# A change to a kernel

A Trainium2 kernel in raw Bass. Each change is traced through the code before it is run; then its result is given, and at the end why.

## The inputs

From the reference program:

~~~python
kernel_name = 'mk_conv_preact_d1_conv_nhwc512_r2_c3d0ce'
_drawn_inputs = setup_inputs
def setup_inputs(seed: int=0):
    np.random.seed(seed)
    _w = jnp.asarray
    def _rec_inputs():
        import jax
        import jax.numpy as jnp
        _gk = jax.random.key(seed)
        x = -0.0003957 + 1 * jax.random.normal(jax.random.fold_in(_gk, 1), (8, 56, 56, 256), jnp.float32)
        return x
    x = _rec_inputs()
    def _L0_conv_setup():
        import jax, jax.numpy as jnp
        import numpy as np
        DIM = 256
        HEADS = 8
        HEAD_DIM = DIM // HEADS
        N_WIN = 7
        TOPK = 4
        SCALE = DIM ** (-0.5)
        def _grid2seq(t, rs):
            B, C, H, W = t.shape
            rh, rw = (H // rs[0], W // rs[1])
            t = t.reshape(B, HEADS, HEAD_DIM, rh, rs[0], rw, rs[1])
            t = t.transpose(0, 1, 3, 5, 4, 6, 2)
            return (t.reshape(B, HEADS, rh * rw, rs[0] * rs[1], HEAD_DIM), rh, rw)
        def _seq2grid(t, rh, rw, rs):
            B, m, nreg, _, d = t.shape
            t = t.reshape(B, m, rh, rw, rs[0], rs[1], d)
            t = t.transpose(0, 1, 6, 2, 4, 3, 5)
            return t.reshape(B, m * d, rh * rs[0], rw * rs[1])
        key = jax.random.key(seed)
        ks = jax.random.split(key, 7)
        B, H, W = (8, 56, 56)
        x = jax.random.normal(ks[0], (B, H, W, DIM), dtype=jnp.float32)
        qkv_w = jax.random.normal(ks[1], (3 * DIM, DIM), dtype=jnp.float32) * DIM ** (-0.5)
        qkv_b = jnp.zeros((3 * DIM,), dtype=jnp.float32)
        lepe_w = jax.random.normal(ks[2], (DIM, 1, 3, 3), dtype=jnp.float32) * 0.1
        lepe_b = jnp.zeros((DIM,), dtype=jnp.float32)
        out_w = jax.random.normal(ks[3], (DIM, DIM), dtype=jnp.float32) * DIM ** (-0.5)
        out_b = jnp.zeros((DIM,), dtype=jnp.float32)
        return {'x': x, 'qkv_w': qkv_w, 'qkv_b': qkv_b, 'lepe_w': lepe_w, 'lepe_b': lepe_b, 'out_w': out_w, 'out_b': out_b}
    _L0_conv_all = _L0_conv_setup()
    _L0_conv_in = {k: v for k, v in _L0_conv_all.items() if k in ('qkv_w', 'qkv_b', 'lepe_w', 'lepe_b', 'out_w', 'out_b')}
    del _L0_conv_all
    return {'x': x, 'L0_conv_qkv_w': _L0_conv_in['qkv_w'], 'L0_conv_qkv_b': _L0_conv_in['qkv_b'], 'L0_conv_lepe_w': _L0_conv_in['lepe_w'], 'L0_conv_lepe_b': _L0_conv_in['lepe_b'], 'L0_conv_out_w': _L0_conv_in['out_w'], 'L0_conv_out_b': _L0_conv_in['out_b']}
def setup_inputs(seed=0):
    import zlib
    import numpy as np
    out = dict(_drawn_inputs(seed))
    spreads = {'L0_conv_qkv_b': (0.0, 0.1), 'L0_conv_lepe_b': (0.0, 0.1), 'L0_conv_out_b': (0.0, 0.1)}
    factors = {}
    for name, (base, spread) in spreads.items():
        noise = np.random.default_rng([zlib.crc32(name.encode()), seed]).standard_normal(out[name].shape)
        drawn = base * np.exp(spread * noise) if base else spread * noise
        out[name] = jnp.asarray(drawn.astype(out[name].dtype))
    for name, factor in factors.items():
        out[name] = (out[name] * factor).astype(out[name].dtype)
    return out
~~~

## The kernel

This version passes the check below.

~~~python
from contextlib import ExitStack
import concourse.bass as bass
from concourse import mybir
F32 = mybir.dt.float32
U32 = mybir.dt.uint32
I32 = mybir.dt.int32
ALU = mybir.AluOpType
ACT = mybir.ActivationFunctionType
AX = mybir.AxisListType
P = 128
NB, H, W, C = 8, 56, 56, 256
HEADS, HD = 8, 32
NWIN, TOPK = 7, 4
RS = H // NWIN
RT = RS * RS
NREG = NWIN * NWIN
ROW = RS * W
TOK = H * W
KC = C // P
HG = P // HD
PAIRS = HEADS // 2
KEYS = TOPK * RT
CH = KEYS // P
TT = 2 * W
NT = ROW // TT
PADW = W + 2
GROUP = C // 32
EPS = 1e-5
SCALE = C ** -0.5
TAPS = 9
IDX_BITS = 6
BY_DMA = (0, 1, 3)
BY_POOL = 2
SLOT = (0, 1, 0, 1, 0, 1, 2)
BACK = (3, 3, 2, 2, 2, 2, 7)
START = 2 * PAIRS + 1
def attention_kernel(nc, x, w_qkv, w_out, b_qkv, b_out, w_tap, b_tap, ident_d, group_d, out):
    x_rows = x.rearrange("g (j p) c -> g p j c", p=TT)
    out_rows = out.rearrange("g (j p) c -> g p j c", p=TT)
    x_img = x.rearrange("(b r) (j p) c -> b p (r j) c", b=NB, p=TT)
    with ExitStack() as ctx:
        def sb(name, shape, dt=F32):
            return ctx.enter_context(nc.sbuf_tensor(name, shape, dt))
        def sem(name):
            return ctx.enter_context(nc.semaphore(name))
        wqkv = sb("wqkv", [P, KC, 3 * C])
        wout = sb("wout", [P, KC, C])
        bqkv = sb("bqkv", [P, 3 * KC])
        bq_scaled = sb("bq_scaled", [P, KC])
        bout = sb("bout", [TT, C])
        taps = sb("taps", [P, KC, TAPS])
        btap = sb("btap", [P, KC])
        ident = sb("ident", [P, P])
        group = sb("group", [P, P])
        x_tok = sb("x_tok", [P, NWIN * NT * C])
        x_in = x_tok[0:TT, :].rearrange("p (t c) -> p t c", c=C)
        v_pad = x_tok[:, 0:KC * PADW * PADW].rearrange("p (k r c) -> p k r c", k=KC, r=PADW)
        xn = sb("xn", [P, KC, TOK])
        k_all = sb("k_all", [P, KC, TOK])
        v_tok = sb("v_tok", [RT, NREG, C])
        lepe = sb("lepe", [P, KC, TOK])
        q_blocks = sb("q_blocks", [P, KC, NWIN, HG, RT])
        o_row = sb("o_row", [P, KC, ROW])
        resid = sb("resid", [TT, NT, C])
        probs = sb("probs", [P, PAIRS, KEYS])
        v_row = probs[:, :, :].rearrange("p a b -> p (a b)")[:, 0:KC * ROW].rearrange("p (k t) -> p k t", k=KC)
        probs_t = sb("probs_t", [P, CH, HEADS * RT])
        k_sel = sb("k_sel", [P, len(set(SLOT)), KC, KEYS])
        v_sel = sb("v_sel", [P, len(set(SLOT)), CH, C])
        neg_max = sb("neg_max", [P, PAIRS])
        denom = sb("denom", [P, PAIRS])
        rdenom = sb("rdenom", [P, PAIRS])
        stats = sb("stats", [P, KC, NWIN, 6])
        mv = sb("mv", [P, KC, 2])
        dev = sb("dev", [P, KC])
        var2 = sb("var2", [P, KC])
        rstd = sb("rstd", [P, KC])
        neg_half = sb("neg_half", [P, KC])
        shift = sb("shift", [P, KC])
        x_sum = sb("x_sum", [P, KC, NREG])
        qk_mean = sb("qk_mean", [P, 2 * KC, NREG])
        affinity = sb("affinity", [NREG, NREG])
        top = sb("top", [NREG, 8])
        top_idx = sb("top_idx", [NREG, 8], U32)
        packed_idx = sb("packed_idx", [NREG, TOPK], I32)
        idx_row = sb("idx_row", [1, NREG], I32)
        bank = [ctx.enter_context(nc.psum_tensor(f"bank{i}", [P, 512], F32)) for i in range(8)]
        weights_in, x_in_done, idx_in = sem("weights_in"), sem("x_in_done"), sem("idx_in")
        v_sel_done = sem("v_sel_done")
        v_sel_in = [sem(f"v_sel_in{i}") for i in range(len(set(SLOT)))]
        resid_in, out_stored = sem("resid_in"), sem("out_stored")
        dve_self = sem("dve_self")
        setup_done, zeros_done = sem("setup_done"), sem("zeros_done")
        x_turned, x_evac, stats_done, mean_done, mean_taken, var_done = map(
            sem, ("x_turned", "x_evac", "stats_done", "mean_done", "mean_taken", "var_done"))
        var_ready, scale_ready, row_normed, region_sums = map(sem, ("var_ready", "scale_ready", "row_normed", "region_sums"))
        var_eps, rstd_ready = sem("var_eps"), sem("rstd_ready")
        v_proj, k_proj, v_evac, k_evac, v_turned, v_tok_evac, pad_clear, pad_evac = map(
            sem, ("v_proj", "k_proj", "v_evac", "k_evac", "v_turned", "v_tok_evac", "pad_clear", "pad_evac"))
        means_proj, means_evac, affinity_done, top_done, lepe_done = map(
            sem, ("means_proj", "means_evac", "affinity_done", "top_done", "lepe_done"))
        q_proj, q_evac_act, q_evac_dve = sem("q_proj"), sem("q_evac_act"), sem("q_evac_dve")
        k_sel_done, scores_done, max_done, exp_done, probs_done = map(
            sem, ("k_sel_done", "scores_done", "max_done", "exp_done", "probs_done"))
        probs_turned, probs_t_evac, attn_done, o_row_done, out_proj, out_evac, resid_ready = map(
            sem, ("probs_turned", "probs_t_evac", "attn_done", "o_row_done", "out_proj", "out_evac", "resid_ready"))
        def by_region(flat):
            return flat.rearrange("p (g r c) -> p r g c", g=NWIN, r=RS)
        def by_image(flat):
            return flat.rearrange("p (r g c) -> p r g c", r=RS, g=NWIN)
        def q_block(s, k, h):
            return q_blocks[s, k, :, h, :].rearrange("p g (r c) -> p r g c", r=RS)
        def slot_uses(g, rc):
            return g * SLOT.count(SLOT[rc]) + SLOT[:rc + 1].count(SLOT[rc])
        def before(r, rc):
            return r - BACK[rc] + 1
        N_WEIGHTS = 8
        def chosen(eng, rr, rc):
            word = eng.value_load(idx_row[0:1, bass.ds(rr * NWIN + rc, 1)])
            return [nc.s_assert_within((word >> (IDX_BITS * j)) & (2 ** IDX_BITS - 1), 0, NREG - 1,
                                       skip_runtime_bounds_check_because="max_index gives one of the 49 regions")
                    for j in range(TOPK)]
        def wait_alone(eng, semaphore, value):
            eng.wait_ge(semaphore, value)
            eng.wait_ge(weights_in, 16 * N_WEIGHTS)
        block = ctx.enter_context(nc.Block())
        @block.sync
        def _(sp):
            sp.dma_start(x_in, x_img[0]).then_inc(x_in_done, 16)
            sp.dma_start(ident[:], ident_d).then_inc(weights_in, 16)
            sp.dma_start(group[:], group_d).then_inc(weights_in, 16)
            sp.dma_start(wqkv[:], w_qkv.rearrange("(k p) o -> p k o", p=P)).then_inc(weights_in, 16)
            sp.dma_start(bqkv[:], b_qkv).then_inc(weights_in, 16)
            sp.dma_start(taps[:], w_tap).then_inc(weights_in, 16)
            sp.dma_start(btap[:], b_tap).then_inc(weights_in, 16)
            sp.dma_start(wout[:], w_out.rearrange("(k p) o -> p k o", p=P)).then_inc(weights_in, 16)
            sp.dma_start(bout[:], b_out).then_inc(weights_in, 16)
            sp.sem_inc(out_stored, START)
            def store_row(g):
                sp.wait_ge(out_evac, START + 2 * g + 2)
                sp.dma_start(out_rows[g], resid[:]).then_inc(out_stored, 16)
            def regions(b, rr, first):
                g = b * NWIN + rr
                for rc in range(NWIN):
                    r = g * NWIN + rc
                    reg = chosen(sp, rr, rc)
                    wait_alone(sp, attn_done, START + before(r, rc))
                    for j in BY_DMA:
                        half = RT * (j % 2)
                        sp.dma_start(v_sel[half:half + RT, SLOT[rc], j // 2, :],
                                     v_tok[:, bass.ds(reg[j], 1), :]).then_inc(v_sel_in[SLOT[rc]], 16)
                    if rc == 2 and not first:
                        store_row(g - 1)
                    if rc == 4:
                        sp.wait_ge(out_stored, START + 16 * g)
                        sp.dma_start(resid[:], x_rows[g]).then_inc(resid_in, 16)
            def image(b, last):
                sp.wait_ge(top_done, b + 1)
                sp.dma_start(idx_row[:], packed_idx[:, 0:1]).then_inc(idx_in, 16)
                wait_alone(sp, idx_in, 16 * (b + 1))
                wait_alone(sp, v_tok_evac, START + 4 * NWIN * (b + 1))
                regions(b, 0, True)
                if not last:
                    sp.wait_ge(lepe_done, NWIN * (b + 1))
                    sp.dma_start(x_in, x_img[b + 1]).then_inc(x_in_done, 16)
                with sp.Fori(1, NWIN) as rr:
                    regions(b, rr, False)
                store_row(b * NWIN + NWIN - 1)
            with sp.Fori(0, NB - 1) as b:
                image(b, False)
            image(NB - 1, True)
            sp.wait_ge(out_stored, START + 16 * NB * NWIN)
        @block.gpsimd
        def _(pool):
            pool.memset(neg_half[:], -0.5).then_inc(zeros_done, 1)
            pool.memset(q_blocks[:, :, :, :, :], 0.0).then_inc(zeros_done, 1)
            def add_bias(g):
                pool.wait_ge(resid_in, 16 * (g + 1))
                pool.tensor_tensor(resid[:], resid[:], bout[:, :].unsqueeze(1).to_broadcast([TT, NT, C]),
                                   ALU.add).then_inc(resid_ready, 1)
            def gather_keys(r, rc, reg):
                pool.wait_ge(scores_done, START + PAIRS * before(r, rc))
                for j in range(TOPK):
                    last = pool.tensor_copy(k_sel[:, SLOT[rc], :, RT * j:RT * (j + 1)],
                                            k_all[:, :, bass.ds(reg[j] * RT, RT)])
                last.then_inc(k_sel_done, 1)
            def gather_values(r, rc, reg):
                pool.wait_ge(attn_done, START + before(r, rc))
                pool.tensor_copy(v_sel[0:RT, SLOT[rc], 1, :],
                                 v_tok[:, bass.ds(reg[BY_POOL], 1), :].rearrange("p n c -> p (n c)")
                                 ).then_inc(v_sel_done, 1)
            def regions(b, rr):
                g = b * NWIN + rr
                reg = None
                for rc in range(NWIN):
                    reg, reg_before = chosen(pool, rr, rc), reg
                    gather_keys(g * NWIN + rc, rc, reg)
                    if rc:
                        gather_values(g * NWIN + rc - 1, rc - 1, reg_before)
                gather_values(g * NWIN + NWIN - 1, NWIN - 1, reg)
                add_bias(g)
            pool.sem_inc(pad_evac, START)
            pool.wait_ge(weights_in, 16 * N_WEIGHTS)
            with pool.Fori(0, NB) as b:
                pool.wait_ge(zeros_done, 2)
                pool.wait_ge(var_eps, b + 1)
                pool.tensor_tensor(rstd[:], var2[:], neg_half[:], ALU.pow).then_inc(rstd_ready, 1)
                wait_alone(pool, x_turned, KC * NWIN * (b + 1))
                pool.memset(v_pad[:, :, 0:PADW:PADW - 1, :], 0.0).then_inc(pad_clear, 1)
                pool.memset(v_pad[:, :, 1:PADW - 1, 0:PADW:PADW - 1], 0.0).then_inc(pad_clear, 1)
                with pool.Fori(0, NWIN) as rr:
                    pool.wait_ge(v_evac, START + KC * (b * NWIN + rr + 1))
                    for k in range(KC):
                        last = pool.tensor_copy(
                            v_pad[:, k, bass.ds(rr * RS + 1, RS), 1:1 + W].rearrange("p r (g c) -> p r g c", g=NWIN),
                            by_region(v_row[:, k, :]))
                    last.then_inc(pad_evac, 1)
                pool.wait_ge(idx_in, 16 * (b + 1))
                wait_alone(pool, k_evac, START + KC * NWIN * (b + 1))
                with pool.Fori(0, NWIN) as rr:
                    regions(b, rr)
        @block.scalar
        def _(act):
            act.wait_ge(weights_in, 16 * N_WEIGHTS)
            act.wait_ge(setup_done, 1)
            for s in (x_evac, v_evac, k_evac, v_tok_evac, probs_t_evac):
                act.sem_inc(s, START)
            def q_evac(g, k):
                act.wait_ge(q_proj, KC * g + k + 1)
                for h in range(HG // 2):
                    s = slice(HD * h, HD * (h + 1))
                    last = act.activation(q_block(s, k, h), by_image(bank[7][s, 0:ROW]), ACT.Identity,
                                          bias=bq_scaled[s, k:k + 1], scale=SCALE)
                last.then_inc(q_evac_act, 1)
            def probs_t_out(r, k):
                act.wait_ge(probs_turned, KC * r + k + 1)
                if k == 0:
                    act.wait_ge(attn_done, START + r)
                act.copy(probs_t[:, k, :], bank[4 + k][:, :]).then_inc(probs_t_evac, 1)
            def exp(r, p):
                act.wait_ge(max_done, PAIRS * r + p + 1)
                act.activation(probs[:, p, :], bank[p][:, 0:KEYS], ACT.Exp, bias=neg_max[:, p:p + 1],
                               accum_out=denom[:, p:p + 1]).then_inc(exp_done, 1)
            def regions(b, rr, last):
                g = b * NWIN + rr
                for rc in range(NWIN):
                    r = g * NWIN + rc
                    more = not (last and rc == NWIN - 1)
                    if more:
                        exp(r + 1, 0)
                    if rc == NWIN - 1 and not last:
                        q_evac(g + 1, 1)
                    if more:
                        exp(r + 1, 1)
                    probs_t_out(r, 0)
                    if rc == NWIN - 2 and not last:
                        q_evac(g + 1, 0)
                    probs_t_out(r, 1)
                    if more:
                        exp(r + 1, 2)
                        exp(r + 1, 3)
            with act.Fori(0, NB) as b:
                for t in range(NWIN):
                    for k in range(KC):
                        n = KC * t + k
                        act.wait_ge(x_turned, KC * NWIN * b + n + 1)
                        act.copy(xn[:, k, ROW * t:ROW * (t + 1)], bank[n % 4][:, 0:ROW]).then_inc(x_evac, 1)
                act.wait_ge(scale_ready, b + 1)
                with act.Fori(0, NWIN) as rr:
                    g = b * NWIN + rr
                    for k in range(KC):
                        act.activation(xn[:, k, bass.ds(rr * ROW, ROW)], xn[:, k, bass.ds(rr * ROW, ROW)], ACT.Identity,
                                       bias=shift[:, k:k + 1], scale=rstd[:, k:k + 1]).then_inc(row_normed, 1)
                    act.wait_ge(v_turned, START + 4 * g)
                    act.wait_ge(pad_evac, START + g)
                    for k in range(KC):
                        act.wait_ge(v_proj, KC * g + k + 1)
                        act.activation(by_region(v_row[:, k, :]), by_image(bank[2 + k][:, 0:ROW]), ACT.Identity,
                                       bias=bqkv[:, 2 * KC + k:2 * KC + k + 1]).then_inc(v_evac, 1)
                    for k in range(KC):
                        act.wait_ge(k_proj, KC * g + k + 1)
                        act.activation(by_region(k_all[:, k, bass.ds(rr * ROW, ROW)]), by_image(bank[k][:, 0:ROW]),
                                       ACT.Identity, bias=bqkv[:, KC + k:KC + k + 1]).then_inc(k_evac, 1)
                    for m in range(4):
                        act.wait_ge(v_turned, START + 4 * g + m + 1)
                        n = min(2, NWIN - 2 * m)
                        act.copy(v_tok[:, bass.ds(rr * NWIN + 2 * m, n), :],
                                 bank[4 + m][0:RT, 0:n * C].rearrange("p (n c) -> p n c", n=n)).then_inc(v_tok_evac, 1)
                act.wait_ge(means_proj, b + 1)
                for m in range(2 * KC):
                    act.activation(qk_mean[:, m, :], bank[0][:, NREG * m:NREG * (m + 1)], ACT.Identity,
                                   bias=bqkv[:, m:m + 1], scale=1.0 / RT).then_inc(means_evac, 1)
                for k in range(KC):
                    q_evac(b * NWIN, k)
                for p in range(PAIRS):
                    exp(b * NREG, p)
                with act.Fori(0, NWIN - 1) as rr:
                    regions(b, rr, False)
                regions(b, NWIN - 1, True)
        @block.vector
        def _(dve):
            own = [0]
            def settle(ins, base):
                own[0] += 1
                ins.then_inc(dve_self, 1)
                wait_alone(dve, dve_self, base + own[0])
            dve.wait_ge(weights_in, 16 * N_WEIGHTS)
            dve.tensor_scalar(bq_scaled[:], bqkv[:, 0:KC], SCALE, None, ALU.mult).then_inc(setup_done, 1)
            PER_REGION = PAIRS
            SELF_A2 = 2
            SELF_TOP = 5
            LEPE_ROW = KC * (TAPS - 1)
            IN_B = SELF_A2 + SELF_TOP + NWIN * LEPE_ROW
            PER_IMAGE = SELF_A2 + SELF_TOP + NWIN * LEPE_ROW + NREG * PER_REGION
            def lepe_row(base, rr):
                o = [lepe[:, k, bass.ds(rr * ROW, ROW)].rearrange("p (r c) -> p r c", c=W) for k in range(KC)]
                for t in range(TAPS):
                    for k in range(KC):
                        src = v_pad[:, k, bass.ds(rr * RS + t // 3, RS), t % 3:t % 3 + W]
                        if t == 0:
                            ins = dve.tensor_scalar(o[k], src, taps[:, k, 0:1], btap[:, k:k + 1], ALU.mult, ALU.add)
                        else:
                            dve.wait_ge(dve_self, base + KC * (t - 1) + k + 1)
                            ins = dve.scalar_tensor_tensor(o[k], src, taps[:, k, t:t + 1], o[k], ALU.mult, ALU.add)
                        if t < TAPS - 1:
                            ins.then_inc(dve_self, 1)
                        elif k == KC - 1:
                            ins.then_inc(lepe_done, 1)
            def sums_row(b, rr):
                dve.wait_ge(row_normed, KC * (b * NWIN + rr + 1))
                for k in range(KC):
                    ins = dve.tensor_reduce(
                        x_sum[:, k, bass.ds(rr * NWIN, NWIN)],
                        xn[:, k, bass.ds(rr * ROW, ROW)].rearrange("p (r g c) -> p g r c", r=RS, g=NWIN), AX.XY, ALU.add)
                ins.then_inc(region_sums, 1)
            for s in (out_evac, o_row_done):
                dve.sem_inc(s, START)
            def q_evac(g, k):
                dve.wait_ge(q_proj, KC * g + k + 1)
                for h in range(HG // 2, HG):
                    s = slice(HD * h, HD * (h + 1))
                    last = dve.tensor_scalar(q_block(s, k, h), by_image(bank[7][s, 0:ROW]), SCALE,
                                             bq_scaled[s, k:k + 1], ALU.mult, ALU.add)
                last.then_inc(q_evac_dve, 1)
            def out_half(g, m):
                if m == 0:
                    dve.wait_ge(resid_ready, g + 1)
                dve.wait_ge(out_proj, 2 * g + m + 1)
                dve.tensor_tensor(resid[:, 2 * m:2 * m + 2, :],
                                  bank[7][0:TT, :].rearrange("p (j c) -> p j c", j=2),
                                  resid[:, 2 * m:2 * m + 2, :], ALU.add).then_inc(out_evac, 1)
            def maximum(r, p):
                dve.wait_ge(scores_done, START + PAIRS * r + p + 1)
                dve.tensor_reduce(neg_max[:, p:p + 1], bank[p][:, 0:KEYS], AX.X, ALU.max,
                                  negate=True).then_inc(max_done, 1)
            def invert(r, p):
                dve.wait_ge(exp_done, PAIRS * r + p + 1)
                dve.reciprocal(rdenom[:, p:p + 1], denom[:, p:p + 1]).then_inc(dve_self, 1)
            def divide(p, base):
                dve.wait_ge(dve_self, base + p + 1)
                dve.tensor_scalar(probs[:, p, :], probs[:, p, :], rdenom[:, p:p + 1], None,
                                  ALU.mult).then_inc(probs_done, 1)
            def take_region(r, rr, rc):
                dve.wait_ge(attn_done, START + r + 1)
                cols = slice(RS * rc, RS * (rc + 1))
                dve.tensor_tensor(o_row[:, :, :].rearrange("p k (r c) -> p k r c", c=W)[:, :, :, cols],
                                  bank[6][:, 0:KC * RT].rearrange("p (k r c) -> p k r c", k=KC, r=RS),
                                  lepe[:, :, bass.ds(rr * ROW, ROW)].rearrange("p k (r c) -> p k r c", c=W)[:, :, :, cols],
                                  ALU.add).then_inc(o_row_done, 1)
            def normalized(r, p, base):
                invert(r, p)
                divide(p, base)
            def regions(b, rr, first, last):
                g = b * NWIN + rr
                for rc in range(NWIN):
                    r = g * NWIN + rc
                    base = b * PER_IMAGE + IN_B + (rr * NWIN + rc) * PER_REGION
                    more = not (last and rc == NWIN - 1)
                    if more:
                        maximum(r + 1, 0)
                    normalized(r, 2, base)
                    if rc == 1 and not first:
                        out_half(g - 1, 1)
                    if rc == NWIN - 1 and not last:
                        q_evac(g + 1, 1)
                    if more:
                        maximum(r + 1, 1)
                    normalized(r, 3, base)
                    if more:
                        normalized(r + 1, 0, base + PER_REGION)
                    if rc:
                        take_region(r - 1, rr, rc - 1)
                    elif not first:
                        take_region(r - 1, rr - 1, NWIN - 1)
                    if rc == NWIN - 2 and not last:
                        q_evac(g + 1, 0)
                    if more:
                        maximum(r + 1, 2)
                    if rc == 0 and not first:
                        out_half(g - 1, 0)
                    if more:
                        normalized(r + 1, 1, base + PER_REGION)
                        maximum(r + 1, 3)
            with dve.Fori(0, NB) as b:
                for t in range(NWIN):
                    for k in range(KC):
                        dve.wait_ge(x_evac, START + KC * NWIN * b + KC * t + k + 1)
                        last = dve.bn_stats(stats[:, k, t, :], xn[:, k, ROW * t:ROW * (t + 1)])
                last.then_inc(stats_done, 1)
                wait_alone(dve, stats_done, b + 1)
                own[0] = 0
                base = b * PER_IMAGE
                for k in range(KC):
                    last = dve.bn_aggr(mv[:, k, :], stats[:, k, :, :])
                last.then_inc(mean_done, 1)
                dve.wait_ge(mean_taken, b + 1)
                settle(dve.tensor_tensor(dev[:], mv[:, :, 0], bank[4][:, 0:KC], ALU.subtract), base)
                settle(dve.tensor_tensor(dev[:], dev[:], dev[:], ALU.mult), base)
                dve.tensor_tensor(var2[:], dev[:], mv[:, :, 1], ALU.add).then_inc(var_done, 1)
                dve.wait_ge(var_ready, b + 1)
                dve.tensor_scalar(var2[:], bank[5][:, 0:KC], EPS, None, ALU.add).then_inc(var_eps, 1)
                dve.wait_ge(rstd_ready, b + 1)
                dve.scalar_tensor_tensor(shift[:], bank[4][:, 0:KC], -1.0, rstd[:], ALU.mult,
                                         ALU.mult).then_inc(scale_ready, 1)
                sums_row(b, 0)
                wait_alone(dve, pad_clear, 2 * (b + 1))
                with dve.Fori(1, NWIN) as rr:
                    sums_row(b, rr)
                    dve.wait_ge(pad_evac, START + b * NWIN + rr + 1)
                    lepe_row(b * PER_IMAGE + SELF_A2 + (rr - 1) * LEPE_ROW, rr - 1)
                own[0] = SELF_A2 + (NWIN - 1) * LEPE_ROW
                dve.wait_ge(affinity_done, b + 1)
                settle(dve.tensor_copy(affinity[:], bank[6][0:NREG, 0:NREG]), base)
                settle(dve.max(top[:], affinity[:]), base)
                settle(dve.max_index(top_idx[:], top[:], affinity[:]), base)
                word = top_idx[:, TOPK - 1:TOPK]
                for j in range(TOPK - 2, -1, -1):
                    ins = dve.scalar_tensor_tensor(packed_idx[:, j:j + 1], word, float(2 ** IDX_BITS),
                                                   top_idx[:, j:j + 1], ALU.mult, ALU.add)
                    word = packed_idx[:, j:j + 1]
                    if j:
                        settle(ins, base)
                    else:
                        ins.then_inc(top_done, 1)
                lepe_row(base + SELF_A2 + SELF_TOP + (NWIN - 1) * LEPE_ROW, NWIN - 1)
                for k in range(KC):
                    q_evac(b * NWIN, k)
                for p in range(PAIRS):
                    maximum(b * NREG, p)
                for p in range(2):
                    normalized(b * NREG, p, base + IN_B)
                regions(b, 0, True, False)
                with dve.Fori(1, NWIN - 1) as rr:
                    regions(b, rr, False, False)
                regions(b, NWIN - 1, False, True)
                take_region(b * NREG + NREG - 1, NWIN - 1, NWIN - 1)
                for m in range(2):
                    out_half(b * NWIN + NWIN - 1, m)
        @block.tensor
        def _(pe):
            pe.wait_ge(weights_in, 16 * N_WEIGHTS)
            pe.wait_ge(zeros_done, 2)
            def project(dst, col, rr, done):
                for k in range(KC):
                    last = pe.matmul(dst[:, 0:ROW], wqkv[:, k, col:col + P], xn[:, k, bass.ds(rr * ROW, ROW)],
                                     start=(k == 0), stop=(k == KC - 1))
                last.then_inc(done, 1)
            for s in (scores_done, attn_done, v_turned):
                pe.sem_inc(s, START)
            def project_q(g, rr, k):
                if k:
                    pe.wait_ge(q_evac_act, KC * g + 1)
                    pe.wait_ge(q_evac_dve, KC * g + 1)
                else:
                    pe.wait_ge(out_evac, START + 2 * (g - 1))
                project(bank[7], P * k, rr, q_proj)
            def out_half(g, m):
                if m == 0:
                    pe.wait_ge(o_row_done, START + NWIN * (g + 1))
                pe.wait_ge(out_evac, START + 2 * g + m)
                for j in (2 * m, 2 * m + 1):
                    for k in range(KC):
                        last = pe.matmul(bank[7][0:TT, C * (j % 2):C * (j % 2 + 1)],
                                         o_row[:, k, TT * j:TT * (j + 1)], wout[:, k, :],
                                         start=(k == 0), stop=(k == KC - 1))
                last.then_inc(out_proj, 1)
            def scores(r, g, rc, p):
                k, h = divmod(2 * p, HG)
                if p == 0:
                    pe.wait_ge(k_sel_done, r + 1)
                if rc == 0 and h == 0:
                    pe.wait_ge(q_evac_act, KC * g + k + 1)
                    pe.wait_ge(q_evac_dve, KC * g + k + 1)
                pe.matmul(bank[p][:, 0:KEYS], q_blocks[:, k, rc, h:h + 2, :].rearrange("p h t -> p (h t)"),
                          k_sel[:, SLOT[rc], k, :], start=True, stop=True).then_inc(scores_done, 1)
            def turn_probs(r, p):
                k = p // 2
                if p % 2 == 0:
                    pe.wait_ge(probs_t_evac, START + KC * (r - 1) + k + 1)
                pe.wait_ge(probs_done, PAIRS * r + p + 1)
                for c in range(CH):
                    at = P * (CH * (p % 2) + c)
                    t = pe.transpose(bank[4 + k][:, at:at + P], probs[:, p, P * c:P * (c + 1)], ident[:])
                if p % 2:
                    t.then_inc(probs_turned, 1)
            def attend(g, r, rc):
                pe.wait_ge(v_sel_in[SLOT[rc]], 16 * len(BY_DMA) * slot_uses(g, rc))
                pe.wait_ge(v_sel_done, r + 1)
                pe.wait_ge(o_row_done, START + r)
                for k in range(KC):
                    pe.wait_ge(probs_t_evac, START + KC * r + k + 1)
                    for c in range(CH):
                        for h in range(HG):
                            head = HG * k + h
                            at = RT * (2 * CH * (h // 2) + 2 * c + h % 2)
                            last = pe.matmul(bank[6][HD * h:HD * (h + 1), RT * k:RT * (k + 1)],
                                             v_sel[:, SLOT[rc], c, HD * head:HD * (head + 1)],
                                             probs_t[:, k, at:at + RT],
                                             start=(c == 0), stop=(c == CH - 1))
                last.then_inc(attn_done, 1)
            def regions(b, rr, first, last):
                g = b * NWIN + rr
                for rc in range(NWIN):
                    r = g * NWIN + rc
                    for p in range(PAIRS):
                        turn_probs(r, p)
                        if rc + 1 < NWIN:
                            scores(r + 1, g, rc + 1, p)
                        elif not last:
                            scores(r + 1, g + 1, 0, p)
                        if p == 0 and rc == 1 and not first:
                            out_half(g - 1, 1)
                        if p == 0 and rc == NWIN - 1 and not last:
                            project_q(g + 1, rr + 1, 1)
                        if p == 1 and rc:
                            attend(g, r - 1, rc - 1)
                        elif p == 1 and not first:
                            attend(g - 1, r - 1, NWIN - 1)
                        if p == 1 and rc == NWIN - 2 and not last:
                            project_q(g + 1, rr + 1, 0)
                        if p == 2 and rc == 0 and not first:
                            out_half(g - 1, 0)
            with pe.Fori(0, NB) as b:
                pe.wait_ge(x_in_done, 16 * (b + 1))
                pe.wait_ge(out_evac, START + 2 * NWIN * b)
                for t in range(NWIN):
                    for k in range(KC):
                        n = KC * t + k
                        if n >= 4:
                            pe.wait_ge(x_evac, START + KC * NWIN * b + n - 3)
                        for j in range(NT):
                            last = pe.transpose(bank[n % 4][:, TT * j:TT * (j + 1)],
                                                x_in[:, NT * t + j, P * k:P * (k + 1)], ident[0:TT, 0:TT])
                        last.then_inc(x_turned, 1)
                pe.wait_ge(mean_done, b + 1)
                pe.matmul(bank[4][:, 0:KC], group[:], mv[:, :, 0], start=True, stop=True).then_inc(mean_taken, 1)
                pe.wait_ge(var_done, b + 1)
                pe.matmul(bank[5][:, 0:KC], group[:], var2[:], start=True, stop=True).then_inc(var_ready, 1)
                pe.wait_ge(scale_ready, b + 1)
                wait_alone(pe, x_evac, START + KC * NWIN * (b + 1))
                with pe.Fori(0, NWIN) as rr:
                    g = b * NWIN + rr
                    pe.wait_ge(row_normed, KC * (g + 1))
                    pe.wait_ge(v_evac, START + KC * g)
                    for k in range(KC):
                        project(bank[2 + k], 2 * C + P * k, rr, v_proj)
                    pe.wait_ge(k_evac, START + KC * g)
                    for k in range(KC):
                        project(bank[k], C + P * k, rr, k_proj)
                    pe.wait_ge(v_evac, START + KC * (g + 1))
                    wait_alone(pe, v_tok_evac, START + 4 * g)
                    for reg in range(NWIN):
                        for k in range(KC):
                            at = C * (reg % 2) + P * k
                            last = pe.transpose(bank[4 + reg // 2][0:RT, at:at + P],
                                                v_row[:, k, RT * reg:RT * (reg + 1)], ident[:])
                        if reg % 2 or reg == NWIN - 1:
                            last.then_inc(v_turned, 1)
                pe.wait_ge(region_sums, NWIN * (b + 1))
                pe.wait_ge(k_evac, START + KC * NWIN * (b + 1))
                for m in range(2 * KC):
                    for k in range(KC):
                        last = pe.matmul(bank[0][:, NREG * m:NREG * (m + 1)], wqkv[:, k, P * m:P * (m + 1)],
                                         x_sum[:, k, :], start=(k == 0), stop=(k == KC - 1))
                last.then_inc(means_proj, 1)
                pe.wait_ge(means_evac, 2 * KC * (b + 1))
                pe.wait_ge(v_tok_evac, START + 4 * NWIN * (b + 1))
                for k in range(KC):
                    last = pe.matmul(bank[6][0:NREG, 0:NREG], qk_mean[:, k, :], qk_mean[:, KC + k, :],
                                     start=(k == 0), stop=(k == KC - 1))
                last.then_inc(affinity_done, 1)
                for k in range(KC):
                    project_q(b * NWIN, 0, k)
                for p in range(PAIRS):
                    scores(b * NREG, b * NWIN, 0, p)
                regions(b, 0, True, False)
                with pe.Fori(1, NWIN - 1) as rr:
                    regions(b, rr, False, False)
                regions(b, NWIN - 1, False, True)
                attend(b * NWIN + NWIN - 1, b * NREG + NREG - 1, NWIN - 1)
                for m in range(2):
                    out_half(b * NWIN + NWIN - 1, m)
def kernel(x, L0_conv_qkv_w, L0_conv_qkv_b, L0_conv_lepe_w, L0_conv_lepe_b, L0_conv_out_w, L0_conv_out_b):
    import numpy as np
    import concourse.bacc as bacc
    from concourse.bass_utils import run_bass_kernel_spmd as run
    def chunked(a):
        a = np.asarray(a)
        return np.ascontiguousarray(np.moveaxis(a.reshape(-1, P, *a.shape[1:]), 0, 1))
    arrays = {
        "x": np.ascontiguousarray(np.asarray(x).reshape(NB * NWIN, ROW, C)),
        "w_qkv": np.ascontiguousarray(np.asarray(L0_conv_qkv_w).T),
        "w_out": np.ascontiguousarray(np.asarray(L0_conv_out_w).T),
        "b_qkv": chunked(L0_conv_qkv_b),
        "b_out": np.ascontiguousarray(np.broadcast_to(np.asarray(L0_conv_out_b), (TT, C))),
        "w_tap": chunked(np.asarray(L0_conv_lepe_w).reshape(C, TAPS)),
        "b_tap": chunked(L0_conv_lepe_b),
        "ident": np.eye(P, dtype=np.float32),
        "group": np.kron(np.eye(P // GROUP), np.full((GROUP, GROUP), 1.0 / GROUP)).astype(np.float32),
    }
    nc = bacc.Bacc("TRN2", target_bir_lowering=False, num_devices=1)
    args = [nc.dram_tensor(f"{n}_dram", list(a.shape), F32, kind="ExternalInput").ap() for n, a in arrays.items()]
    out = nc.dram_tensor("out_dram", [NB * NWIN, ROW, C], F32, kind="ExternalOutput").ap()
    attention_kernel(nc, *args, out)
    r = run(nc, [{f"{n}_dram": a for n, a in arrays.items()}], core_ids=[0])
    return r.results[0]["out_dram"].reshape(NB, H, W, C)
~~~

## The check

Each version is built for the chip and then run in the instruction-level simulator with its race detector on. The run must end, and the outputs must be finite and agree with the reference within bounds. A version can fail by a data race, a semaphore race, a deadlock, NaN or inf, wrong values, a read of memory that it has not written, or a refusal by the build. The simulator fills memory that was never written with NaN and refuses most reads of bytes that still belong to an earlier tile.

## Change 1, to the kernel above

~~~diff
--- before.py
+++ after.py
@@ -28,6 +28,7 @@
 EPS = 1e-5
 SCALE = C ** -0.5
 TAPS = 9
+ACT_TAPS = 3
 IDX_BITS = 6
 BY_DMA = (0, 1, 3)
 BY_POOL = 2
@@ -67,6 +68,9 @@
         probs_t = sb("probs_t", [P, CH, HEADS * RT])
         k_sel = sb("k_sel", [P, len(set(SLOT)), KC, KEYS])
         v_sel = sb("v_sel", [P, len(set(SLOT)), CH, C])
+        tap_products = [probs_t[:, :, 0:ROW],
+                        k_sel[:, :, :, :].rearrange("p s k t -> p (s k t)")[:, 0:KC * ROW].rearrange(
+                            "p (k t) -> p k t", k=KC)]
         neg_max = sb("neg_max", [P, PAIRS])
         denom = sb("denom", [P, PAIRS])
         rdenom = sb("rdenom", [P, PAIRS])
@@ -99,6 +103,7 @@
             sem, ("v_proj", "k_proj", "v_evac", "k_evac", "v_turned", "v_tok_evac", "pad_clear", "pad_evac"))
         means_proj, means_evac, affinity_done, top_done, lepe_done = map(
             sem, ("means_proj", "means_evac", "affinity_done", "top_done", "lepe_done"))
+        taps_done, taps_added, lepe_begun = sem("taps_done"), sem("taps_added"), sem("lepe_begun")
         q_proj, q_evac_act, q_evac_dve = sem("q_proj"), sem("q_evac_act"), sem("q_evac_dve")
         k_sel_done, scores_done, max_done, exp_done, probs_done = map(
             sem, ("k_sel_done", "scores_done", "max_done", "exp_done", "probs_done"))
@@ -110,6 +115,10 @@
             return flat.rearrange("p (r g c) -> p r g c", r=RS, g=NWIN)
         def q_block(s, k, h):
             return q_blocks[s, k, :, h, :].rearrange("p g (r c) -> p r g c", r=RS)
+        def lepe_row(k, rr):
+            return lepe[:, k, bass.ds(rr * ROW, ROW)].rearrange("p (r c) -> p r c", c=W)
+        def tap_input(t, k, rr):
+            return v_pad[:, k, bass.ds(rr * RS + t // 3, RS), t % 3:t % 3 + W]
         def slot_uses(g, rc):
             return g * SLOT.count(SLOT[rc]) + SLOT[:rc + 1].count(SLOT[rc])
         def before(r, rc):
@@ -199,7 +208,22 @@
                         gather_values(g * NWIN + rc - 1, rc - 1, reg_before)
                 gather_values(g * NWIN + NWIN - 1, NWIN - 1, reg)
                 add_bias(g)
+            def pad_row(b, rr):
+                wait_alone(pool, v_evac, START + KC * (b * NWIN + rr + 1))
+                for k in range(KC):
+                    last = pool.tensor_copy(
+                        v_pad[:, k, bass.ds(rr * RS + 1, RS), 1:1 + W].rearrange("p r (g c) -> p r g c", g=NWIN),
+                        by_region(v_row[:, k, :]))
+                last.then_inc(pad_evac, 1)
+            def add_taps(g, rr):
+                row = lepe[:, :, bass.ds(rr * ROW, ROW)]
+                wait_alone(pool, taps_done, ACT_TAPS * g + 2)
+                pool.tensor_tensor(row, row, tap_products[0], ALU.add).then_inc(taps_added, 1)
+                wait_alone(pool, taps_done, ACT_TAPS * g + 3)
+                wait_alone(pool, taps_added, g + 1)
+                pool.tensor_tensor(row, row, tap_products[1], ALU.add).then_inc(lepe_begun, 1)
             pool.sem_inc(pad_evac, START)
+            pool.sem_inc(lepe_begun, START)
             pool.wait_ge(weights_in, 16 * N_WEIGHTS)
             with pool.Fori(0, NB) as b:
                 pool.wait_ge(zeros_done, 2)
@@ -208,13 +232,11 @@
                 wait_alone(pool, x_turned, KC * NWIN * (b + 1))
                 pool.memset(v_pad[:, :, 0:PADW:PADW - 1, :], 0.0).then_inc(pad_clear, 1)
                 pool.memset(v_pad[:, :, 1:PADW - 1, 0:PADW:PADW - 1], 0.0).then_inc(pad_clear, 1)
-                with pool.Fori(0, NWIN) as rr:
-                    pool.wait_ge(v_evac, START + KC * (b * NWIN + rr + 1))
-                    for k in range(KC):
-                        last = pool.tensor_copy(
-                            v_pad[:, k, bass.ds(rr * RS + 1, RS), 1:1 + W].rearrange("p r (g c) -> p r g c", g=NWIN),
-                            by_region(v_row[:, k, :]))
-                    last.then_inc(pad_evac, 1)
+                pad_row(b, 0)
+                with pool.Fori(1, NWIN) as rr:
+                    pad_row(b, rr)
+                    add_taps(b * NWIN + rr - 1, rr - 1)
+                add_taps(b * NWIN + NWIN - 1, NWIN - 1)
                 pool.wait_ge(idx_in, 16 * (b + 1))
                 wait_alone(pool, k_evac, START + KC * NWIN * (b + 1))
                 with pool.Fori(0, NWIN) as rr:
@@ -225,6 +247,44 @@
             act.wait_ge(setup_done, 1)
             for s in (x_evac, v_evac, k_evac, v_tok_evac, probs_t_evac):
                 act.sem_inc(s, START)
+            def normalize(rr):
+                for k in range(KC):
+                    act.activation(xn[:, k, bass.ds(rr * ROW, ROW)], xn[:, k, bass.ds(rr * ROW, ROW)], ACT.Identity,
+                                   bias=shift[:, k:k + 1], scale=rstd[:, k:k + 1]).then_inc(row_normed, 1)
+            def multiply_taps(g, rr, whole=False):
+                act.wait_ge(pad_evac, START + g + (1 if whole else 2))
+                act.wait_ge(lepe_begun, START + g)
+                for t in range(ACT_TAPS):
+                    for k in range(KC):
+                        if t == 0:
+                            last = act.activation(lepe_row(k, rr), tap_input(t, k, rr), ACT.Identity,
+                                                  bias=btap[:, k:k + 1], scale=taps[:, k, t:t + 1])
+                        else:
+                            last = act.activation(
+                                tap_products[t - 1][:, k, :].rearrange("p (r c) -> p r c", c=W),
+                                tap_input(t, k, rr), ACT.Copy, scale=taps[:, k, t:t + 1])
+                    last.then_inc(taps_done, 1)
+            def qkv_row(b, rr, first, last):
+                g = b * NWIN + rr
+                act.wait_ge(v_turned, START + 4 * g)
+                act.wait_ge(pad_evac, START + g)
+                for k in range(KC):
+                    act.wait_ge(v_proj, KC * g + k + 1)
+                    act.activation(by_region(v_row[:, k, :]), by_image(bank[2 + k][:, 0:ROW]), ACT.Identity,
+                                   bias=bqkv[:, 2 * KC + k:2 * KC + k + 1]).then_inc(v_evac, 1)
+                for k in range(KC):
+                    act.wait_ge(k_proj, KC * g + k + 1)
+                    act.activation(by_region(k_all[:, k, bass.ds(rr * ROW, ROW)]), by_image(bank[k][:, 0:ROW]),
+                                   ACT.Identity, bias=bqkv[:, KC + k:KC + k + 1]).then_inc(k_evac, 1)
+                if not last:
+                    normalize(rr + 1)
+                for m in range(4):
+                    act.wait_ge(v_turned, START + 4 * g + m + 1)
+                    n = min(2, NWIN - 2 * m)
+                    act.copy(v_tok[:, bass.ds(rr * NWIN + 2 * m, n), :],
+                             bank[4 + m][0:RT, 0:n * C].rearrange("p (n c) -> p n c", n=n)).then_inc(v_tok_evac, 1)
+                if not first:
+                    multiply_taps(g - 1, rr - 1)
             def q_evac(g, k):
                 act.wait_ge(q_proj, KC * g + k + 1)
                 for h in range(HG // 2):
@@ -266,30 +326,16 @@
                         act.wait_ge(x_turned, KC * NWIN * b + n + 1)
                         act.copy(xn[:, k, ROW * t:ROW * (t + 1)], bank[n % 4][:, 0:ROW]).then_inc(x_evac, 1)
                 act.wait_ge(scale_ready, b + 1)
-                with act.Fori(0, NWIN) as rr:
-                    g = b * NWIN + rr
-                    for k in range(KC):
-                        act.activation(xn[:, k, bass.ds(rr * ROW, ROW)], xn[:, k, bass.ds(rr * ROW, ROW)], ACT.Identity,
-                                       bias=shift[:, k:k + 1], scale=rstd[:, k:k + 1]).then_inc(row_normed, 1)
-                    act.wait_ge(v_turned, START + 4 * g)
-                    act.wait_ge(pad_evac, START + g)
-                    for k in range(KC):
-                        act.wait_ge(v_proj, KC * g + k + 1)
-                        act.activation(by_region(v_row[:, k, :]), by_image(bank[2 + k][:, 0:ROW]), ACT.Identity,
-                                       bias=bqkv[:, 2 * KC + k:2 * KC + k + 1]).then_inc(v_evac, 1)
-                    for k in range(KC):
-                        act.wait_ge(k_proj, KC * g + k + 1)
-                        act.activation(by_region(k_all[:, k, bass.ds(rr * ROW, ROW)]), by_image(bank[k][:, 0:ROW]),
-                                       ACT.Identity, bias=bqkv[:, KC + k:KC + k + 1]).then_inc(k_evac, 1)
-                    for m in range(4):
-                        act.wait_ge(v_turned, START + 4 * g + m + 1)
-                        n = min(2, NWIN - 2 * m)
-                        act.copy(v_tok[:, bass.ds(rr * NWIN + 2 * m, n), :],
-                                 bank[4 + m][0:RT, 0:n * C].rearrange("p (n c) -> p n c", n=n)).then_inc(v_tok_evac, 1)
+                normalize(0)
+                qkv_row(b, 0, True, False)
+                with act.Fori(1, NWIN - 1) as rr:
+                    qkv_row(b, rr, False, False)
+                qkv_row(b, NWIN - 1, False, True)
                 act.wait_ge(means_proj, b + 1)
                 for m in range(2 * KC):
                     act.activation(qk_mean[:, m, :], bank[0][:, NREG * m:NREG * (m + 1)], ACT.Identity,
                                    bias=bqkv[:, m:m + 1], scale=1.0 / RT).then_inc(means_evac, 1)
+                multiply_taps(b * NWIN + NWIN - 1, NWIN - 1, True)
                 for k in range(KC):
                     q_evac(b * NWIN, k)
                 for p in range(PAIRS):
@@ -309,19 +355,17 @@
             PER_REGION = PAIRS
             SELF_A2 = 2
             SELF_TOP = 5
-            LEPE_ROW = KC * (TAPS - 1)
+            LEPE_ROW = KC * (TAPS - ACT_TAPS - 1)
             IN_B = SELF_A2 + SELF_TOP + NWIN * LEPE_ROW
             PER_IMAGE = SELF_A2 + SELF_TOP + NWIN * LEPE_ROW + NREG * PER_REGION
-            def lepe_row(base, rr):
-                o = [lepe[:, k, bass.ds(rr * ROW, ROW)].rearrange("p (r c) -> p r c", c=W) for k in range(KC)]
-                for t in range(TAPS):
-                    for k in range(KC):
-                        src = v_pad[:, k, bass.ds(rr * RS + t // 3, RS), t % 3:t % 3 + W]
-                        if t == 0:
-                            ins = dve.tensor_scalar(o[k], src, taps[:, k, 0:1], btap[:, k:k + 1], ALU.mult, ALU.add)
-                        else:
-                            dve.wait_ge(dve_self, base + KC * (t - 1) + k + 1)
-                            ins = dve.scalar_tensor_tensor(o[k], src, taps[:, k, t:t + 1], o[k], ALU.mult, ALU.add)
+            def add_lepe_taps(base, g, rr):
+                dve.wait_ge(lepe_begun, START + g + 1)
+                for t in range(ACT_TAPS, TAPS):
+                    for k in range(KC):
+                        if t > ACT_TAPS:
+                            dve.wait_ge(dve_self, base + KC * (t - ACT_TAPS - 1) + k + 1)
+                        ins = dve.scalar_tensor_tensor(lepe_row(k, rr), tap_input(t, k, rr), taps[:, k, t:t + 1],
+                                                       lepe_row(k, rr), ALU.mult, ALU.add)
                         if t < TAPS - 1:
                             ins.then_inc(dve_self, 1)
                         elif k == KC - 1:
@@ -423,11 +467,9 @@
                 dve.scalar_tensor_tensor(shift[:], bank[4][:, 0:KC], -1.0, rstd[:], ALU.mult,
                                          ALU.mult).then_inc(scale_ready, 1)
                 sums_row(b, 0)
-                wait_alone(dve, pad_clear, 2 * (b + 1))
                 with dve.Fori(1, NWIN) as rr:
                     sums_row(b, rr)
-                    dve.wait_ge(pad_evac, START + b * NWIN + rr + 1)
-                    lepe_row(b * PER_IMAGE + SELF_A2 + (rr - 1) * LEPE_ROW, rr - 1)
+                    add_lepe_taps(b * PER_IMAGE + SELF_A2 + (rr - 1) * LEPE_ROW, b * NWIN + rr - 1, rr - 1)
                 own[0] = SELF_A2 + (NWIN - 1) * LEPE_ROW
                 dve.wait_ge(affinity_done, b + 1)
                 settle(dve.tensor_copy(affinity[:], bank[6][0:NREG, 0:NREG]), base)
@@ -442,7 +484,7 @@
                         settle(ins, base)
                     else:
                         ins.then_inc(top_done, 1)
-                lepe_row(base + SELF_A2 + SELF_TOP + (NWIN - 1) * LEPE_ROW, NWIN - 1)
+                add_lepe_taps(base + SELF_A2 + SELF_TOP + (NWIN - 1) * LEPE_ROW, b * NWIN + NWIN - 1, NWIN - 1)
                 for k in range(KC):
                     q_evac(b * NWIN, k)
                 for p in range(PAIRS):
~~~

### Trace

1. Hunks, in order.
- `ACT_TAPS = 3`: a constant.
- `tap_products`: two views, `probs_t[:, :, 0:ROW]` and the first `KC*ROW` elements of `k_sel`.
- Semaphores `taps_done`, `taps_added`, `lepe_begun`.
- Helpers `lepe_row(k, rr)` and `tap_input(t, k, rr)`, now shared.
- Pool: `pad_row`, `add_taps`; `lepe_begun` gets START; the row loop is peeled.
- ACT: `normalize`, `multiply_taps`, `qkv_row`; normalisation of row rr+1 moves ahead of the `v_tok` copies; the row loop is peeled at both ends.
- DVE: `LEPE_ROW` becomes KC*5; `add_lepe_taps` does taps 3 to 8; the waits on `pad_clear` and `pad_evac` go.

2. Shapes. CH = 256/128 = 2 and KC = 2. `probs_t` is [128, 2, 512], so view 0 is [128, 2, 448]. `k_sel` is [128, 3, 2, 256], 1536 elements per partition, and 896 fit. `row` is [128, 2, 448], matching both products. Each `[:, k, :]` rearranges to (8, 56), as does `tap_input`. No new SBUF is allocated.

3. Operand legality. `pool.tensor_tensor` reads and writes only SBUF. ACT's Identity with a [P,1] bias and scale is the form `normalize` uses. The Copy form takes `scale=taps[:, k, t:t + 1]` and no bias. The Trainium skill (ScalarE activation tables) says scale and bias may be immediates or per-partition SBUF pointers, and that Copy has its own operand handling, without details. Nothing printed forbids a pointer scale with Copy; a small risk remains with the builder.

4. Arithmetic. Tap 0 gives `src*w0 + btap`; taps 1 and 2 go to the products; Pool adds each once; DVE adds `t` from 3 to 8. That is nine taps and one bias. `t // 3` is 0 for ACT's three taps, with column offsets 0, 1, 2.

5. Does ACT read padded rows before they exist? For row 0 of image 0, taps need v_pad rows 0 to 9 across the whole row (DVE's t=6..8 reach row 9); row 9 is written by `pad_row(b, 1)`. ACT in `qkv_row(b, 1)` calls `multiply_taps(0, 0)` and waits `pad_evac` >= START+2, which is after two pad rows. Middle, rr=4: g=3 waits START+5. Last row: `whole=True`, g=6, START+7; no eighth row exists and row 57 is border. These counts fit.

6. Borders: `pad_clear` is waited on by nobody now. Does anything order the two memsets before ACT's read? They precede `pad_row(b, 0)` on Pool. Each Q7 core begins its share of an instruction only when it has finished its share of the one before, and completion needs all eight cores, per the Trainium skill's GPSIMD page. So a completed padding copy implies both memsets have landed. ACT waits on that copy, and DVE comes behind through `taps_done` and `lepe_begun`. The memsets and copies touch disjoint bytes. The removed wait was redundant.

7. Pool's chain. For g=0 the first add waits `taps_done` >= 2. ACT raises it after k=1 of each t, and its FIFO covers k=0. Lepe and product 0 are then ready. The second add waits 3 and `taps_added` >= 1, which covers the read of a row just written on the same engine. For g=1 the values are 5, 6 and 2; for g=55, 167, 168 and 56. Each semaphore has one incrementing engine after the START increment.

8. Reuse of the products. ACT waits `lepe_begun` >= START+g before row g. At g=1 that is one second add, which itself followed the completed first add, so both views were read. At g=0 the START increment meets it.

9. Product 0 against the attention phase. `probs_t_out(r, 0)` overwrites `probs_t`. Is the last Pool read ordered first? `probs_turned` needs `probs_done` from DVE, issued after `add_lepe_taps` of the last row, which waited START+g+1. That closes it. Going into the next image, ACT writes `probs_t` after `scale_ready` and `pad_evac`; `x_turned` came from PE after its last attend, so the old readers are finished.

10. Product 1 against `gather_keys`. Pool's final add reads `k_sel` and its later copy writes `k_sel` slot 0, with no wait on `lepe_begun` between. Is this write after read loose? Both act per partition, so the same core owns the bytes, and a core finishes N before N+1. The skill's stale hazard concerns a different core's partitions. `wait_alone(pool, k_evac, ...)` and the idx wait lie between too. ACT's writes there precede `taps_done` 3g+3, which Pool waited for. PE's reads in the earlier image precede its `x_turned`.

11. Lepe across images. DVE's `take_region` for region 48 precedes its last `out_evac`, for which PE waits (`START + 2 * NWIN * b`) before the turns. ACT's first lepe write lies behind `pad_evac`, behind `x_turned`. The x_tok overwrite waits `lepe_done`; ACT's reads precede it via `taps_done`, Pool, `lepe_begun`, DVE.

12. DVE counts. Taps 3 to 7 increment for two k: 10 = `KC * (9-3-1)`. At t=4 the waits are base+1 and base+2; at t=8, base+9 and base+10. Row 0 has base 2 after two settles, and the next row base 12. `own[0] = SELF_A2 + 60` then matches, and IN_B = 77 matches 2+5+70. The t=3 read is covered by `lepe_begun`.

13. ACT's reordered `normalize(rr + 1)`. It touches xn row rr+1, whose earlier copies are ordered through `x_evac` and `scale_ready`. Rows: 0 before, 1 in the peeled call, 2 to 6 in the loop rr=1..5. PE may project row rr+1 earlier, but banks 0 to 3 still need `v_evac`/`k_evac`, and banks 4 to 7 `v_tok_evac`.

14. Cycles? ACT row rr needs `pad_evac` START+g+1; Pool gives it after `add_taps` of row rr-2, whose taps ACT issued in row rr-1. Row 1 needs no adds first. DVE `sums_row(6)` follows row 4's adds, fed by ACT in `qkv_row(5)`, so `means_proj` is reached. ACT then multiplies row 6; Pool adds; DVE, after top, adds its taps and goes on to q_evac. SP's idx DMA needs only `top_done`. No cycle.

15. Weighing. No fault followed. The riskiest accesses are the borrowed `k_sel` and `probs_t`, closed by `act.wait_ge(lepe_begun, START + g)` and by DVE's wait for START+g+1. Residual doubt lies in Copy with a pointer scale and in how the detector sees Pool's unguarded border memsets. The forecast is a pass.

Verdict before the run: it passes the check (chance of passing: 84 in 100).

### Result

The version failed with a data race.

~~~text
RaceCondition: Single-core race (core 0)
WRITE(k_sel) without proper synchronization with prior op READ(k_sel) which is Pool instruction #38, but this WRITE is only synchronized with Pool instructions through #37.
Prior Instruction I-1413 :  PL TensorTensor wait:S[weights_in]>=128 out=[dt.float32@lepe_set+2688:[[6272, 128], [3136, 2], [1, 448]]] in=[dt.float32@lepe_set+2688:[[6272, 128], [3136, 2], [1, 448]], dt.float32@k_sel_set:[[1536, 128], [1, 896]]] op=AluOpType.add  update:S[lepe_begun]++1
Current Instruction I-1445 :  PL TensorCopy out=[dt.float32@k_sel_set:[[1536, 128], [256, 2], [1, 64]]] in=[dt.float32@k_all_set:R[Pool_tmp_1452][[6272, 128], [3136, 2], [1, 64]]] 
~~~

## Trying a fix

Pool's TensorCopy I-1445 writes `k_sel` slot 0 in `gather_keys`, and Pool instruction #38, the TensorTensor I-1413, still counts as reading `k_sel`. I-1413 is the second add of row 6 in `add_taps`; its operand `tap_products[1]` is the first 896 elements of `k_sel`. It raises `lepe_begun`, but Pool then waits only for `idx_in` and `k_evac`, and neither follows that add. Its own wait on `taps_added` reaches the first add, likely #37. Step 10 dismissed the pair on core ownership. The alias `tap_products[1]` set it off. A repair can make Pool wait for `lepe_begun` at START + NWIN * (b + 1) before the gathers. One wait per image, ahead of the loop, covers slots 0 and 1; the other borrowed view, `probs_t`, is already guarded.

~~~diff
--- before.py
+++ after.py
@@ -238,4 +238,5 @@
                     add_taps(b * NWIN + rr - 1, rr - 1)
                 add_taps(b * NWIN + NWIN - 1, NWIN - 1)
+                wait_alone(pool, lepe_begun, START + NWIN * (b + 1))
                 pool.wait_ge(idx_in, 16 * (b + 1))
                 wait_alone(pool, k_evac, START + KC * NWIN * (b + 1))
~~~

Each row raises `lepe_begun` once, so after image b it stands at START + 7 * (b + 1), exactly the count waited for: 16 for image 0, 72 for image 7. The add needs nothing from the later gathers, so no cycle arises, and the next increment is issued behind the wait. The remaining risk is a second fault so far hidden, in the borrowed `probs_t`, the border memsets or the numbers; the ordering traced for each holds. Chance of passing: 88 in 100.

The patched version passed the check.

The pass confirms that the missing wait was the fault that the check named; the patched version was not run on a chip. The patch cures it, and gives up only the overlap of Pool's last add with its first gather. The wait could also stand after the one on `k_evac`. Two slips: "waits only for `idx_in` and `k_evac`" leaves out `weights_in` and `scores_done`; and "72 for image 7" should be 9 + 56 = 65.

## Why change 1 failed

The rule behind the message: a Pool compute instruction's write after an earlier Pool compute instruction's read of the same bytes needs a satisfied wait ordered after the reader's completion, directly or through other engines' semaphores, or an explicit drain of Pool between the two.

Of the waits in between, `idx_in` descends from `top_done`, which DVE issues before it waits for row 6's `lepe_begun`. `scores_done` asks for START + 4*(-2) = 1 in the first image, and, in the first gather of each later image, for a count reached in the previous image's last regions.

In the original kernel Pool never read `k_sel`; its readers were PE matmuls, guarded by `scores_done`.

Both operands start at partition 0 and span 128, so each core owns the same partitions in both. The Trainium skill's GPSIMD page has a core finish its share of N before starting N+1. By that page only the checker objects here; no chip run was made.

The trace in hindsight. Step 10 visited the pair and closed it wrongly: "a core finishes N before N+1". That answers the chip, by the GPSIMD page. It does not answer the check, whose race detector was never shown to accept Pool program order. The printed code argued otherwise. `add_taps` waits on `taps_added` between two Pool adds with the same partition map, and Pool waits on `zeros_done`, which its own memsets raise.

The step also leaned on "the idx wait" and `wait_alone(pool, k_evac, ...)` without following either to the add. Step 14 already had the answer in "SP's idx DMA needs only `top_done`". Step 15 then called the borrowed `k_sel` closed by ACT's wait for START+g and by DVE's for START+g+1. Neither holds back Pool's gather after the add of row 6.

Step 6 relies on similar core reasoning, though with a completed later copy as the signal. The patched version leaves the removed `pad_clear` wait out and passes. Step 3's doubt about Copy with a pointer scale also did not matter in that passing run.

To carry over. When a view lends one buffer to a new phase, take the last borrowed read and the next write even if both are on Pool, and look for a wait that is ordered after that read, directly or through a chain, or for an explicit drain between the two. Per-core order may settle the chip, but this check asks for the wait or an explicit drain.
